# A change to a kernel

A Trainium2 kernel in raw Bass. Each change is traced through the code before it is run; then its result is given, and at the end why.

## The inputs

From the reference program:

~~~python
kernel_name = 'mk_rec_standalone_d1_rec_r8_b88c2e'
~~~

The reference program's inputs, by name, type and shape:

~~~text
r_user: int32 [2048, 1]
r_item: int32 [2048, 3]
r_rec_his: int32 [2048, 200, 3]
L0_rec_table_user: float32 [6250, 64]
L0_rec_table_i1: float32 [1000, 32]
L0_rec_table_i2: float32 [1000, 32]
L0_rec_table_i3: float32 [1000, 32]
L0_rec_w_att1: float32 [36, 384]
L0_rec_b_att1: float32 [36]
L0_rec_w_att2: float32 [1, 36]
L0_rec_b_att2: float32 [1]
L0_rec_w1: float32 [200, 256]
L0_rec_b1: float32 [200]
L0_rec_a1: float32 [200]
L0_rec_g1: float32 [200]
L0_rec_be1: float32 [200]
L0_rec_w2: float32 [80, 200]
L0_rec_b2: float32 [80]
L0_rec_a2: float32 [80]
L0_rec_g2: float32 [80]
L0_rec_be2: float32 [80]
L0_rec_w3: float32 [1, 80]
L0_rec_b3: float32 [1]
~~~

## The kernel

This version passes the check below. Parts that the changes do not touch are left out, as marked.

~~~python
from contextlib import ExitStack
import concourse.bass as bass
from concourse import mybir
F32 = mybir.dt.float32
BF16 = mybir.dt.bfloat16
I32 = mybir.dt.int32
U32 = mybir.dt.uint32
ALU = mybir.AluOpType
ACT = mybir.ActivationFunctionType
AX = mybir.AxisListType
FEAT = (1, 2, 0)
def build(nc, r_user, r_item, r_his, table_user, table_i1, table_i2, table_i3, w_att1, b_att1,
          w_att2, b_att2, w1, b1, a1, g1, be1, w2, b2, a2, g2, be2, w3, b3, out):
    B, HIST, NF = r_his.shape
    V, D = table_i1.shape
    VU, DU = table_user.shape
    HID = w_att1.shape[0]
    H1, H2 = w1.shape[0], w2.shape[0]
    tables = (table_i1, table_i2, table_i3)
    E = NF * D
    EPS = 1e-8
    ROUND = 1.5 * 2.0 ** 23
    POS = HIST // 2
    POSP = 112
    HI, LO = 40, 25
    MID = LO // 2
    FAR = 2.0 ** 100
    HB = 8
    LP = LO + 1
    HJ, U, W = HB + NF * HI, NF * LP, NF * LO
    TILE, HALF = 128, 64
    TILES = B // TILE
    STEPS = 16
    SLOTS = 32
    PER = 16
    RING = 6
    MH = H1 // 2
    ROUNDS = ((0, 4), (4, 8), (8, 12), (12, 16), (16, 19), (19, 22), (22, 25))
    NR = len(ROUNDS)
    assert HI * LO == V and HJ <= 128 and STEPS * 8 == TILE and 2 * POS == HIST
    with ExitStack() as ctx:
        def sb(name, shape, dt=F32):
            return ctx.enter_context(nc.sbuf_tensor(name, shape, dt))
        def pb(name, shape, dt=F32):
            return ctx.enter_context(nc.psum_tensor(name, shape, dt))
        def sem(name):
            return ctx.enter_context(nc.semaphore(name))
        scoretab_flat = sb("scoretab", [128, 2 * NF * HALF * 3 * LO], BF16)
        scoretab = scoretab_flat[:, :].rearrange("p (h j b k v) -> p h j b k v", h=2, j=NF, b=HALF, k=3)
        scores_flat = sb("scores_b", [HJ, TILE * 3 * LO], BF16)
        scores_b = scores_flat[:, :].rearrange("p (b k v) -> p b k v", k=3, v=LO)
        wsum_ring = sb("wsum_ring", [128, 2, W, TILE // 4])
        weightsum = sb("weightsum", [128, 4, LO, TILE // 4])
        onehot_hi = sb("onehot_hi", [POSP, RING, PER, HJ], BF16)
        onehot_lo = sb("onehot_lo", [POS, 2, PER, NF, LP], BF16)
        scaled_lo = sb("scaled_lo", [POS, 2, PER, 3, U], BF16)
# ... lines 57 to 61 left out
        parts = sb("parts", [POS, 2, PER, 3, 2], BF16)
# ... lines 63 to 78 left out
        table_blk = sb("table_blk", [HJ, LO, NF, D])
# ... lines 80 to 94 left out
        vcol = sb("vcol", [E, 2])
        browseT = sb("browseT", [E, TILE])
        userT = sb("userT", [DU, TILE])
        weights_flat = weightsum[:, :, :, :].rearrange("p w l b -> p (w l b)")
        w1_rows = weights_flat[0:MH, 0:2 * (2 * E + DU)].rearrange("p (m k) -> p m k", m=2)
        wa = weights_flat[0:HID, 2048:2048 + 4 * E].rearrange("p (a j e) -> p a j e", a=4, j=NF)
        wd = weights_flat[0:HID + 1, 2560:2560 + E + 1]
        w2col = weights_flat[0:HID + 1, 2688:2688 + E + 1]
        w1T = sb("w1T", [E, 3, 2, MH])
# ... lines 104 to 110 left out
        x1_rows = nc.dram_tensor("x1_rows", [MH, 2, B], F32).ap()
# ... lines 112 to 116 left out
        tail1 = scoretab_flat[0:MH, :].bitcast(F32)
        gate1 = tail1[:, 0:2 * B].rearrange("p (m b) -> p m b", m=2)
        norm1 = tail1[:, 2 * B:4 * B].rearrange("p (m b) -> p m b", m=2)
        tail2 = wsum_ring[0:H2, :, :, :].rearrange("p a u b -> p (a u b)")
        x2, gate2 = tail2[:, 0:B], tail2[:, B:2 * B]
        norm2 = weightsum[0:H2, :, :, :].rearrange("p a l b -> p (a l b)")[:, 0:B]
        sel = pb("sel", [128, 4, 512])
        wsum_ps = pb("wsum_ps", [128, 2, 512])
        acc = pb("acc", [128, 512])
        misc = pb("misc", [128, 512])
# ... lines 127 to 159 left out
        scaled_ready = sem("scaled_ready")
        wsum_full = sem("wsum_full")
        wsum_copied = sem("wsum_copied")
        scoretab_zero = sem("scoretab_zero")
        scoretab_clear = sem("scoretab_clear")
        scoretab_in = [sem(f"scoretab_in{c}") for c in range(5)]
        weightsum_in = sem("weightsum_in")
        split_full = sem("split_full")
        split_copied = sem("split_copied")
        task_full = sem("task_full")
        task_copied = sem("task_copied")
# ... lines 171 to 181 left out
        out_done = sem("out_done")
        def hi_first(j):
            return HB + j * HI
        def ring_slot(n):
            return n % 5 if n < STEPS - 1 else RING - 1
        def sums_before(k, n):
            return 2 * k - (8 if 5 <= n < STEPS - 1 else 10 if n < 5 else 2 * STEPS - 2)
        def ring_used(k, n):
            return not isinstance(k, int) or sums_before(k, n) > 0
        prologue = (["attw"] + [("tableT", i) for i in range(7)] + [("digit", 1, 0), ("digit", 0, 0), "item", "query",
                                                                    "w1T", "w1uT", "w2T"])
        DIGITS0 = prologue.index(("digit", 0, 0)) + 1
        ITEM0 = prologue.index("item") + 1
        QUERY0 = prologue.index("query") + 1
        def bank(seq):
            b = sel[:, seq % 4, :] if isinstance(seq, int) and seq < len(prologue) else misc[:, :]
            return b, b.bitcast(BF16)
        def split_bank(first, r):
            banks = [acc[:, :], misc[:, :], wsum_ps[:, 0, :]] + [sel[:, i, :] for i in range(4)]
            n = ROUNDS[r][1] - ROUNDS[r][0]
            return (banks[r] if first else acc[:, :])[:, 0:n * TILE].rearrange("p (b l) -> p b l", l=n)
        FIN = ["finish", "layer1"]
        PARTS = 7
        FIN_SLOT = 9
        EVERY = {0: "item", 1: "query", 2: ("digit", 1, 1), 3: ("digit", 0, 1), FIN_SLOT + PARTS - 1: "finish",
                 FIN_SLOT + PARTS: "layer1", 19: "userT", 20: ("digit", 1, 0), 21: ("digit", 0, 0)}
        IN_FIRST = {s: w for s, w in EVERY.items() if w not in FIN}
        IN_LAST = {s: w for s, w in EVERY.items() if w not in ("item", "query", ("digit", 1, 0), ("digit", 0, 0))}
        def tasks_of(t):
            if isinstance(t, int) and t == 0:
                return IN_FIRST
            return IN_LAST if isinstance(t, int) and t == TILES - 1 else EVERY
        def tasks_start(t):
            if isinstance(t, int) and t == 0:
                return len(prologue)
            return (t - 1) * len(EVERY) + (len(prologue) + len(IN_FIRST))
        def task_before(t, slot):
            return tasks_start(t) + sorted(tasks_of(t)).index(slot)
        LAST_FIN = tasks_start(TILES - 1) + len(IN_LAST)
        ROWS = (0, 16, 32, 64, 96, 128)
        CHUNKS = len(ROWS) - 1
        split_at = {}
        for r, (l0, l1) in enumerate(ROUNDS):
            for piece in ("all", 1, 2):
                split_at[7 + len(split_at)] = (r, piece)
        SPLIT_DONE = 3 * NR
        LAG = 5
        AHEAD = 2
        N_SMALL = 2 * NF + 1 + 3 + 8
        EARLY = 3
        RUN = 7
# ... lines 233 to 236 left out
        def _(sp):
            def await_ge(signal, value):
                sp.wait_ge(signal, value)
                if not isinstance(value, int):
                    sp.sem_inc(sp_passed, 1)
# ... lines 242 to 261 left out
            def load_rows(h):
                await_ge(digits_b_ready, 2 * h)
                sp.dma_start(raw[:, :], his_rows[bass.ds(h * 2 * HALF, 2 * HALF), :]).then_inc(raw_in, 16)
            def turn_hi(t, n):
                k = t * STEPS + n
                await_ge(hi_ready, k + 1)
                await_ge(lo_rows_ready, k + 1)
                if not (isinstance(k, int) and k < 4):
                    await_ge(sel_full, 2 * k - 6)
                sp.dma_start(hiT[:, n % 4, 0:PER * POSP].rearrange("p (g l) -> p g l", g=PER),
                             onehot_hi[:, ring_slot(n), :, :].rearrange("p g h -> p (g h)"), transpose=True
                             ).then_inc(hiT_in[n % 4], 16)
            def place_scores(t, c):
                await_ge(split_copied, SPLIT_DONE * (t + 1))
                b0, b1 = ROWS[c], ROWS[c + 1]
                if isinstance(t, int) and t == 0:
                    sp.wait_ge(scoretab_zero, b0 // HALF + 1)
                else:
                    await_ge(sel_full, SLOTS * t - (SLOTS - b1 // 4))
                hb, rows = b0 // HALF, slice(b0 % HALF, b0 % HALF + b1 - b0)
                for j in range(NF):
                    r = slice(hi_first(j), hi_first(j) + HI)
                    sp.dma_start(scoretab[r, hb, j, rows, :, :].rearrange("p b k v -> p (b k v)"),
                                 scores_b[r, b0:b1, :, :].rearrange("p b k v -> p (b k v)")
                                 ).then_inc(scoretab_in[c], 16)
            def keep_x1(t):
                await_ge(task_copied, task_before(t + 1, FIN_SLOT + PARTS) + 1)
                sp.dma_start(x1_rows[:, :, bass.ds(t * TILE, TILE)], x1_tile[:, :, :]).then_inc(x1_out, 16)
            def tile(t, last=False):
                for n in range(STEPS):
                    if n == 14 and not last:
                        place_scores(t + 1, 0)
                    if n + AHEAD < STEPS:
                        turn_hi(t, n + AHEAD)
                    elif not last:
                        turn_hi(t + 1, n + AHEAD - STEPS)
                    if n < 2:
                        place_scores(t, 3 + n)
                    if n in (2, 9) and not last:
                        load_rows(2 * t + 2 + n // 9)
                    if n == 11 and not last and not (isinstance(t, int) and t == 0):
                        keep_x1(t - 1)
                    if n == 11 and last:
                        sp.wait_ge(x1_out, 16 * (TILES - 2))
                        sp.wait_ge(scoretab_in[CHUNKS - 1], TILES * NF * 16)
                        sp.dma_start(x1[:, :, 0:(TILES - 2) * TILE], x1_rows[:, :, 0:(TILES - 2) * TILE]).then_inc(x1_in, 16)
                    if n >= 14 and not last:
                        place_scores(t + 1, n - 13)
# ... lines 310 to 322 left out
        def _(pool):
            n_step = [0]
            def await_ge(signal, value):
                pool.wait_ge(signal, value)
                if not isinstance(value, int):
                    pool.sem_inc(pool_passed, 1)
            def chain(ins):
                n_step[0] += 1
                ins.then_inc(pool_step, 1)
                pool.wait_ge(pool_step, n_step[0])
            def copy_item_ids(t, made):
                pool.tensor_copy(ids_now[:, 0:NF], ids_u[:, bass.ds(t, 1), 0:NF].rearrange("p o f -> p (o f)")
                                 ).then_inc(ids_ready, 1)
                await_ge(ids_ready, made)
            def gather_items(features):
                for j in features:
                    pool.indirect_dma_start(out=item_rows[:, j, :], out_offset=None, in_=tables[FEAT[j]],
                                            in_offset=bass.IndirectOffsetOnAxis(ap=ids_now[:, j:j + 1], axis=0)
                                            ).then_inc(item_rows_in, 16)
            def gather_users(t, made):
                pool.tensor_copy(ids_now[:, NF:NF + 1], ids_u[:, bass.ds(t, 1), NF:NF + 1].rearrange("p o f -> p (o f)")
                                 ).then_inc(ids_ready, 1)
                await_ge(ids_ready, made)
                pool.indirect_dma_start(out=user_rows[:, :], out_offset=None, in_=table_user,
                                        in_offset=bass.IndirectOffsetOnAxis(ap=ids_now[:, NF:NF + 1], axis=0)
                                        ).then_inc(user_rows_in, 16)
# ... lines 349 to 351 left out
                def twice(ap):
                    return ap.unsqueeze(2).to_broadcast([POS, PER, 2])
# ... lines 354 to 370 left out
            def step(t, n, last=False):
                split(t, n)
                if n == 1 and not last:
                    await_ge(task_full, task_before(t, 0) + 1)
                    copy_item_ids(t + 2, 2 * t + 3)
                    gather_items((0,))
                if n == 2 and not last:
                    gather_items((1, 2))
                if n == 3:
                    if not (isinstance(t, int) and t == 0):
                        await_ge(task_full, tasks_start(t) - 2)
                    gather_users(t, 2 * t + (3 if last else 4))
            chain(pool.memset(identf[:, :], 0.0))
            chain(pool.affine_select(out=identf[:, :], in_=identf[:, :], compare_op=ALU.not_equal, fill=1.0,
# ... lines 385 to 421 left out
        def _(pe):
            def await_ge(signal, value):
                pe.wait_ge(signal, value)
                if not isinstance(value, int):
                    pe.sem_inc(pe_passed, 1)
            def hi_columns(s4, g):
                return onehot_hi[0:POS, s4, g, :]
            def read_scores(t, s):
                k = t * SLOTS + s
                if s % 2 == 0:
                    pe.wait_ge(hiT_in[s // 2 % 4], 16 * (t * (STEPS // 4) + s // 8 + 1))
                if 4 * s in ROWS:
                    pe.wait_ge(scoretab_in[ROWS.index(4 * s)], (t + 1) * (NF * 16))
                if not (isinstance(k, int) and k < 2):
                    pe.wait_ge(score_ready, k - 1)
                for c in range(8):
                    b = (s % 16) * 4 + c // 2
                    o = sel[:, 2 * (s % 2) + c // 4, (c % 4) * W:(c % 4 + 1) * W].rearrange("p (j v) -> p j v", j=NF)
                    g = (s % 2) * 8 + c
                    rows = hiT[0:HJ, s // 2 % 4, g * POSP:g * POSP + 128]
                    for i in range(3):
                        mm = pe.matmul(o, rows, scoretab[0:HJ, s // 16, :, b, i, :],
                                       start=(i == 0), stop=(i == 2))
                mm.then_inc(sel_full, 1)
            def add_scores(t, s):
                k = t * SLOTS + s
                n = s // 2
                pe.wait_ge(scaled_ready, t * STEPS + n + 1)
                if not (isinstance(k, int) and k < 2):
                    pe.wait_ge(wsum_copied, k - 1)
                for b in range(4):
                    for i in range(6):
                        g = (s % 2) * 8 + 2 * b + i // 3
                        mm = pe.matmul(wsum_ps[:, s % 2, b * W:(b + 1) * W].rearrange("p (j v) -> p j v", j=NF),
                                       hi_columns(ring_slot(n), g),
                                       scaled_lo[:, n % 2, g, i % 3, :].rearrange("p (j v) -> p j v", j=NF)[:, :, 0:LO],
                                       start=(i == 0), stop=(i == 5))
                mm.then_inc(wsum_full, 1)
# ... lines 460 to 475 left out
            def task(what, seq, t, part=0, parts_n=1):
                def share(items):
                    return items[part * len(items) // parts_n:(part + 1) * len(items) // parts_n]
# ... lines 479 to 514 left out
                elif name == "digit":
                    hb, kind = what[2], what[1]
                    await_ge(digits_b_ready, (t * 2 + hb) * 2 + 2 - kind)
                    src = digits_b[:, kind, :].rearrange("p (l f) -> p f l", f=NF)
                    for j in range(NF):
# ... lines 520 to 525 left out
                    if isinstance(t, int) and t == 0:
                        await_ge(mapq_ready, 1)
                    mm = pe.matmul(misc[0:E + 1, 0:TILE], mapq[:, :], item_now[:, :], start=True, stop=True)
                elif name == "finish":
                    if part == 0:
                        await_ge(weightsum_in, (t + 1) * (4 * NF * 16))
                    for lo in share(range(LO)):
                        mm = pe.matmul(misc[0:E, 0:TILE].rearrange("p (w b) -> p w b", w=4),
                                       table_blk[:, lo, :, :].rearrange("p j e -> p (j e)"),
                                       weightsum[0:HJ, :, lo, :], start=(lo == 0), stop=(lo == LO - 1))
                elif name == "userT":
                    await_ge(user_rows_in, (t + 1) * 16)
                    mm = pe.transpose(misc[0:DU, 0:TILE], user_rows[:, :], identf[:, :])
                elif name == "layer1":
                    items = item_prev[:, :]
                    if isinstance(t, int) and t >= TILES - 2:
                        items = item_last[:, :] if t == TILES - 2 else item_now[0:E, :]
                    for m in range(2):
                        o = misc[0:MH, m * TILE:(m + 1) * TILE]
                        pe.matmul(o, w1T[:, 0, m, :], items, start=True, stop=False)
                        pe.matmul(o, w1T[:, 1, m, :], browseT[:, :], start=False, stop=False)
                        mm = pe.matmul(o, w1T[0:DU, 2, m, :], userT[:, :], start=False, stop=True)
                if part == parts_n - 1:
                    mm.then_inc(task_full, 1)
            def slot(t, s, last=False):
                read_scores(t, s)
                here = tasks_of(t)
                if FIN_SLOT <= s < FIN_SLOT + PARTS:
                    end = FIN_SLOT + PARTS - 1
                    if end in here:
                        task("finish", task_before(t, end), t - 1, s - FIN_SLOT, PARTS)
                elif s in here:
                    what = here[s]
                    of = t
                    if what in ("item", "query", ("digit", 1, 0), ("digit", 0, 0)):
                        of = t + 1
                    elif what == "layer1":
                        of = t - 1
                    task(what, task_before(t, s), of)
                if s >= LAG:
                    add_scores(t, s - LAG)
                elif not (isinstance(t, int) and t == 0):
                    add_scores(t - 1, s - LAG + SLOTS)
                if s in split_at and not last:
                    r, piece = split_at[s]
                    if r == 0 and piece == "first":
                        await_ge(task_copied, task_before(t, 1) + 1)
                    split_piece(r, piece, SPLIT_DONE * (t + 1) + (3 * r + (piece if piece in (1, 2) else 0)))
            pe.wait_ge(const_ready, 1)
# ... lines 575 to 610 left out
        def _(act):
# ... lines 612 to 629 left out
                act.dma_start(par2[:, i:i + 1], v.rearrange("(p o) -> p o", o=1)).then_inc(small_in, 16)
                n_small += 1
            assert n_small == N_SMALL
            def copy_sums(t, s):
                act.wait_ge(wsum_full, t * SLOTS + s + 1)
                k = t * 4 + s // 8
                if s % 8 == 0 and not (isinstance(k, int) and k < 2):
                    act.wait_ge(weightsum_in, NF * 16 * (k - 1))
                act.activation(wsum_ring[:, (s // 8) % 2, :, 4 * (s % 8):4 * (s % 8) + 4]
                               .rearrange("p u b -> p b u"),
                               wsum_ps[:, s % 2, 0:4 * W].rearrange("p (b u) -> p b u", b=4), ACT.Copy
                               ).then_inc(wsum_copied, 1)
            def split_copy(r, stage, full, first=False):
                act.wait_ge(split_full, full)
                act.activation(scores_b[:, :, stage, slice(*ROUNDS[r])], split_bank(first, r), ACT.Copy
                               ).then_inc(split_copied, 1)
            def task(what, seq, t):
                misc, misc_b = bank(seq)
                act.wait_ge(task_full, seq + 1)
                name = what if isinstance(what, str) else what[0]
                if name == "attw":
                    act.activation(vcol[:, :], misc[0:E, 0:2], ACT.Copy).then_inc(vcol_ready, 1)
                    act.activation(mapq[0:E, E:E + 1], misc[0:E, 0:1], ACT.Copy)
                    ins = act.activation(mapq[E:E + 1, :], misc[E:E + 1, 2:E + 3], ACT.Copy)
                elif name == "tableT":
                    i = what[1]
                    w = min(4, LO - 4 * i)
                    ins = act.activation(tableT[0:E, 4 * i:4 * i + w, :].rearrange("p l h -> p (l h)"),
                                         misc[0:E, 0:w * HJ], ACT.Copy)
                elif name == "w1T":
                    ins = act.activation(w1T[:, 0:2, :, :].rearrange("p g m h -> p (g m h)"), misc[0:E, 0:4 * MH], ACT.Copy)
                elif name == "w1uT":
                    ins = act.activation(w1T[0:DU, 2, :, :].rearrange("p m h -> p (m h)"), misc[0:DU, 0:2 * MH], ACT.Copy)
                elif name == "w2T":
                    ins = act.activation(w2T[:, :, :].rearrange("p m h -> p (m h)"), misc[0:MH, 0:2 * H2], ACT.Copy)
                elif name == "digit":
                    kind, hb = what[1], what[2]
                    if not (isinstance(t, int) and t == 0):
                        if kind == 1:
                            act.wait_ge(hi_ready, (t - 1) * STEPS + 8 * hb + 8)
                        else:
                            act.wait_ge(lo_ready, (t - 1) * STEPS + 8 * hb + 8)
                    src = misc_b[0:POS, 0:2 * NF * HALF]
                    ins = act.activation(digits[:, hb, kind, :, :, :].rearrange("p g j d -> p j g d"),
                                         src.rearrange("p (j g) -> p j g", j=NF).unsqueeze(3)
                                         .to_broadcast([POS, NF, 2 * HALF, 2]), ACT.Copy)
                elif name == "item":
                    if not (isinstance(t, int) and t <= 1):
                        act.activation(item_prev[:, :], item_last[:, :], ACT.Copy).then_inc(item_kept, 1)
                        act.wait_ge(item_kept, 2 * t - 2)
                    if not (isinstance(t, int) and t == 0):
                        act.activation(item_last[:, :], item_now[0:E, :], ACT.Copy).then_inc(item_kept, 1)
                        act.wait_ge(item_kept, 2 * t - 1)
                    ins = act.activation(item_now[0:E, :], misc[0:E, 0:TILE], ACT.Copy)
                elif name == "query":
                    ins = act.activation(queryT[:, :], misc[0:E + 1, 0:TILE], ACT.Copy)
                elif name == "finish":
                    ins = act.activation(browseT[:, :], misc[0:E, 0:TILE], ACT.Copy)
                elif name == "userT":
                    ins = act.activation(userT[:, :], misc[0:DU, 0:TILE], ACT.Copy)
                elif name == "layer1":
                    direct = isinstance(t, int) and t >= TILES - 2
                    if direct:
                        act.wait_ge(scoretab_in[CHUNKS - 1], TILES * NF * 16)
                    for m in range(2):
                        o = x1[:, m, t * TILE:(t + 1) * TILE] if direct else x1_tile[:, m, :]
                        ins = act.activation(o, misc[0:MH, m * TILE:(m + 1) * TILE], ACT.Identity, bias=par1[:, 0, m:m + 1])
                ins.then_inc(task_copied, 1)
            def collect_sums(t, w, j):
                k = 4 * t + w
                if j == 0:
                    act.wait_ge(wsum_copied, 8 * k + 8)
                    if not (isinstance(k, int) and k < 1):
                        act.wait_ge(weightsum_in, NF * 16 * k)
                    if w == 0 and not (isinstance(t, int) and t == 0):
                        act.wait_ge(task_full, task_before(t, FIN_SLOT + PARTS - 1) + 1)
                r = slice(hi_first(j) if j else 0, hi_first(j) + HI)
                act.dma_start(weightsum[r, w, :, :].rearrange("p l b -> p (l b)"),
                              wsum_ring[r, w % 2, j * LO:(j + 1) * LO, :].rearrange("p l b -> p (l b)")
                              ).then_inc(weightsum_in, 16)
            def scale_raw(h):
                act.wait_ge(raw_in, 16 * (h + 1))
                act.activation(raw_f[:, :], raw[:, :], ACT.Identity, bias=offset[:, :], scale=1.0 / LO
                               ).then_inc(raw_f_ready, 1)
            def lo_rows(t, n):
                k = t * STEPS + n
                hb, g0 = n // 8, (n % 8) * PER
                if n in (0, 8):
                    if isinstance(t, int) and t == 0 and n == 0:
                        act.wait_ge(task_copied, DIGITS0)
                    elif n == 0:
                        act.wait_ge(task_copied, tasks_start(t))
                    else:
                        act.wait_ge(task_copied, task_before(t, 3) + 1)
                if ring_used(k, n):
                    act.wait_ge(wsum_full, sums_before(k, n))
                low = digits[:, hb, 0, g0:g0 + PER, :, 0]
                rows = onehot_hi[0:POS, ring_slot(n), :, 1:1 + 2 * NF].rearrange("p g (j i) -> p g j i", i=2)
                act.activation(rows[:, :, :, 0], low, ACT.Identity, bias=centre[:, :])
                act.activation(rows[:, :, :, 1], low, ACT.Square, bias=centre[:, :]).then_inc(lo_rows_ready, 1)
            def slot(t, s, last=False):
                here = tasks_of(t)
                if s in here:
                    what = here[s]
                    of = t
                    if what in ("item", "query", ("digit", 1, 0), ("digit", 0, 0)):
                        of = t + 1
                    elif what in FIN:
                        of = t - 1
                    task(what, task_before(t, s), of)
                if s >= LAG:
                    copy_sums(t, s - LAG)
                elif not (isinstance(t, int) and t == 0):
                    copy_sums(t - 1, s - LAG + SLOTS)
                ahead = s // 2 + AHEAD
                if s % 2 == 0 and ahead < STEPS:
                    lo_rows(t, ahead)
                elif s % 2 == 0 and not last:
                    lo_rows(t + 1, ahead - STEPS)
                if s in (4, 5, 6) and not (isinstance(t, int) and t == 0):
                    collect_sums(t - 1, 3, s - 4)
                for w, first in enumerate((16, 20, 28)):
                    if first <= s < first + NF:
                        collect_sums(t, w, s - first)
                if s in (8, 23) and not last:
                    scale_raw(2 * t + 2 + s // 23)
                if s == SLOTS - 2 and not last and not (isinstance(t, int) and t == 0):
                    act.wait_ge(x1_out, 16 * t)
                if s in split_at and split_at[s][1] != "first" and not last:
                    r, piece = split_at[s]
                    stage = piece if piece in (1, 2) else 0
                    if r == 0 and stage == 0:
                        for c in range(CHUNKS):
                            act.wait_ge(scoretab_in[c], (t + 1) * (NF * 16))
                    split_copy(r, stage, SPLIT_DONE * (t + 1) + (3 * r + stage + 1))
# ... lines 765 to 783 left out
            for s in range(SLOTS):
                slot(TILES - 1, s, last=True)
            for s in range(SLOTS - LAG, SLOTS):
                copy_sums(TILES - 1, s)
            for j in range(NF):
                collect_sums(TILES - 1, 3, j)
            for i, what in enumerate(FIN):
                task(what, LAST_FIN + i, TILES - 1)
            act.wait_ge(dve_tail, 1)
# ... lines 793 to 808 left out
            for q in range(4):
                c = slice(q * 512, (q + 1) * 512)
                act.activation(gate2[:, c], x2[:, c], ACT.Sigmoid, bias=dice[0:H2, 2, 4:5], scale=dice[0:H2, 2, 3:4])
                act.activation(norm2[:, c], x2[:, c], ACT.Identity, bias=dice[0:H2, 2, 4:5],
                               scale=dice[0:H2, 2, 3:4]).then_inc(gate_ready, 1)
            for q in range(4):
                act.wait_ge(head_full, 4 + q + 1)
# ... lines 816 to 818 left out
        def _(dve):
            def onehot_high(t, n):
                k = t * STEPS + n
                hb, g0 = n // 8, (n % 8) * PER
                if n == 0:
                    dve.wait_ge(task_copied, DIGITS0 - 1 if isinstance(t, int) and t == 0 else tasks_start(t) - 1)
                elif n == 8:
                    dve.wait_ge(task_copied, task_before(t, 2) + 1)
                if ring_used(k, n):
                    dve.wait_ge(wsum_full, sums_before(k, n))
                dve.tensor_tensor(onehot_hi[0:POS, ring_slot(n), :, HB:].rearrange("p g (j v d) -> p g j v d", j=NF, d=2),
                                  digits[:, hb, 1, g0:g0 + PER, :, :].unsqueeze(3)
                                  .to_broadcast([POS, PER, NF, HI // 2, 2]),
                                  iota_hi[:, :].rearrange("p (v d) -> p v d", d=2).unsqueeze(1).unsqueeze(1)
                                  .to_broadcast([POS, PER, NF, HI // 2, 2]),
                                  ALU.is_equal).then_inc(hi_ready, 1)
            def onehot_low(t, n):
                k = t * STEPS + n
                hb, g0 = n // 8, (n % 8) * PER
                if n == 0:
                    dve.wait_ge(task_copied, DIGITS0 if isinstance(t, int) and t == 0 else tasks_start(t))
                elif n == 8:
                    dve.wait_ge(task_copied, task_before(t, 3) + 1)
                if not (isinstance(k, int) and k < 2):
                    dve.wait_ge(scaled_ready, k - 1)
                dve.tensor_tensor(onehot_lo[:, n % 2, :, :, :].rearrange("p q j (v d) -> p (q j) v d", d=2),
                                  digits[:, hb, 0, g0:g0 + PER, :, :].rearrange("p g j d -> p (g j) d").unsqueeze(2)
                                  .to_broadcast([POS, PER * NF, LP // 2, 2]),
                                  iota_lo[:, :].rearrange("p (v d) -> p v d", d=2).unsqueeze(1)
                                  .to_broadcast([POS, PER * NF, LP // 2, 2]),
                                  ALU.is_equal).then_inc(lo_ready, 1)
            def pick(t, s):
                k = t * SLOTS + s
                n = s // 2
                g0 = (s % 2) * 8
                dve.wait_ge(sel_full, k + 1)
                dve.tensor_reduce(score_j[:, n % 2, g0:g0 + 8, :].rearrange("p (q c) j -> p q (c j)", q=2),
                                  sel[0:POS, 2 * (s % 2):2 * (s % 2) + 2, 0:4 * W].rearrange("p q (c v) -> p q c v", v=LO),
                                  AX.X, ALU.max).then_inc(score_ready, 1)
# ... lines 858 to 958 left out
            def chain(ins):
                tail_n[0] += 1
                ins.then_inc(dve_tail_pre, 1)
                dve.wait_ge(dve_tail_pre, tail_n[0])
            def moments(x, rows, m0, m1, q0):
                for m in range(m0, m1):
                    for q in range(q0, 4):
                        ins = dve.bn_stats(stats[0:rows, m, q, :], x(m)[:, q * 512:(q + 1) * 512])
                chain(ins)
                for m in range(m0, m1):
                    ins = dve.bn_aggr(mv[0:rows, m, :], stats[0:rows, m, :, :].rearrange("p q s -> p (q s)"))
                chain(ins)
                dve.tensor_scalar(dice[0:rows, m0:m1, 0], mv[0:rows, m0:m1, 1], float(B) / (B - 1), EPS,
                                  ALU.mult, ALU.add).then_inc(dve_tail, 1)
            def affine(rows, m0, m1, gamma, beta, alpha):
                d = dice[0:rows, m0:m1, :]
                dve.tensor_scalar(d[:, :, 5], alpha, -1.0, 1.0, ALU.mult, ALU.add)
                chain(dve.reciprocal(d[:, :, 2], d[:, :, 1]))
                chain(dve.tensor_tensor(d[:, :, 3], d[:, :, 2], gamma, ALU.mult))
                chain(dve.tensor_tensor(d[:, :, 6], mv[0:rows, m0:m1, 0], d[:, :, 3], ALU.mult))
                dve.tensor_tensor(d[:, :, 4], beta, d[:, :, 6], ALU.subtract).then_inc(dve_tail, 1)
# ... lines 980 to 999 left out
_INS = ['r_user', 'r_item', 'r_rec_his', 'L0_rec_table_user', 'L0_rec_table_i1', 'L0_rec_table_i2',
# ... lines 1001 to 1003 left out
def kernel(**inputs):
# ... lines 1005 to 1009 left out
    for name in _INS:
        a = np.ascontiguousarray(inputs[name])
        arrays[f"in_{name}_dram"] = a
        args.append(nc.dram_tensor(f"in_{name}_dram", a.shape, mybir.dt.from_np(a.dtype), kind="ExternalInput").ap())
    rows = inputs["r_user"].shape[0]
    out = nc.dram_tensor("out_0_dram", (rows,), F32, kind="ExternalOutput").ap()
# ... lines 1016 to 1019 left out
~~~

## The check

Each version is built for the chip and then run in the instruction-level simulator with its race detector on. The run must end, and the outputs must be finite and agree with the reference within bounds. A version can fail by a data race, a semaphore race, a deadlock, NaN or inf, wrong values, a read of memory that it has not written, or a refusal by the build. The simulator fills memory that was never written with NaN and refuses most reads of bytes that still belong to an earlier tile.

## Change 1, to the kernel above

~~~diff
--- before.py
+++ after.py
@@ -33,7 +33,7 @@
     STEPS = 16
     SLOTS = 32
     PER = 16
-    RING = 6
+    RING = 8
     MH = H1 // 2
     ROUNDS = ((0, 4), (4, 8), (8, 12), (12, 16), (16, 19), (19, 22), (22, 25))
     NR = len(ROUNDS)
@@ -49,8 +49,7 @@
         scoretab = scoretab_flat[:, :].rearrange("p (h j b k v) -> p h j b k v", h=2, j=NF, b=HALF, k=3)
         scores_flat = sb("scores_b", [HJ, TILE * 3 * LO], BF16)
         scores_b = scores_flat[:, :].rearrange("p (b k v) -> p b k v", k=3, v=LO)
-        wsum_ring = sb("wsum_ring", [128, 2, W, TILE // 4])
-        weightsum = sb("weightsum", [128, 4, LO, TILE // 4])
+        weightsum = sb("weightsum", [128, LO, TILE])
         onehot_hi = sb("onehot_hi", [POSP, RING, PER, HJ], BF16)
         onehot_lo = sb("onehot_lo", [POS, 2, PER, NF, LP], BF16)
         scaled_lo = sb("scaled_lo", [POS, 2, PER, 3, U], BF16)
@@ -95,7 +94,7 @@
         vcol = sb("vcol", [E, 2])
         browseT = sb("browseT", [E, TILE])
         userT = sb("userT", [DU, TILE])
-        weights_flat = weightsum[:, :, :, :].rearrange("p w l b -> p (w l b)")
+        weights_flat = weightsum[:, :, :].rearrange("p l b -> p (l b)")
         w1_rows = weights_flat[0:MH, 0:2 * (2 * E + DU)].rearrange("p (m k) -> p m k", m=2)
         wa = weights_flat[0:HID, 2048:2048 + 4 * E].rearrange("p (a j e) -> p a j e", a=4, j=NF)
         wd = weights_flat[0:HID + 1, 2560:2560 + E + 1]
@@ -117,9 +116,9 @@
         tail1 = scoretab_flat[0:MH, :].bitcast(F32)
         gate1 = tail1[:, 0:2 * B].rearrange("p (m b) -> p m b", m=2)
         norm1 = tail1[:, 2 * B:4 * B].rearrange("p (m b) -> p m b", m=2)
-        tail2 = wsum_ring[0:H2, :, :, :].rearrange("p a u b -> p (a u b)")
+        tail2 = onehot_hi[0:H2, :, :, :].rearrange("p r g h -> p (r g h)").bitcast(F32)
         x2, gate2 = tail2[:, 0:B], tail2[:, B:2 * B]
-        norm2 = weightsum[0:H2, :, :, :].rearrange("p a l b -> p (a l b)")[:, 0:B]
+        norm2 = weightsum[0:H2, :, :].rearrange("p l b -> p (l b)")[:, 0:B]
         sel = pb("sel", [128, 4, 512])
         wsum_ps = pb("wsum_ps", [128, 2, 512])
         acc = pb("acc", [128, 512])
@@ -160,10 +159,10 @@
         scaled_ready = sem("scaled_ready")
         wsum_full = sem("wsum_full")
         wsum_copied = sem("wsum_copied")
+        sums_step = sem("sums_step")
         scoretab_zero = sem("scoretab_zero")
         scoretab_clear = sem("scoretab_clear")
         scoretab_in = [sem(f"scoretab_in{c}") for c in range(5)]
-        weightsum_in = sem("weightsum_in")
         split_full = sem("split_full")
         split_copied = sem("split_copied")
         task_full = sem("task_full")
@@ -183,11 +182,11 @@
         def hi_first(j):
             return HB + j * HI
         def ring_slot(n):
-            return n % 5 if n < STEPS - 1 else RING - 1
-        def sums_before(k, n):
-            return 2 * k - (8 if 5 <= n < STEPS - 1 else 10 if n < 5 else 2 * STEPS - 2)
-        def ring_used(k, n):
-            return not isinstance(k, int) or sums_before(k, n) > 0
+            return n % RING
+        def sums_before(k):
+            return 2 * (k - RING + 1)
+        def ring_used(k):
+            return not isinstance(k, int) or k >= RING
         prologue = (["attw"] + [("tableT", i) for i in range(7)] + [("digit", 1, 0), ("digit", 0, 0), "item", "query",
                                                                     "w1T", "w1uT", "w2T"])
         DIGITS0 = prologue.index(("digit", 0, 0)) + 1
@@ -200,11 +199,12 @@
             banks = [acc[:, :], misc[:, :], wsum_ps[:, 0, :]] + [sel[:, i, :] for i in range(4)]
             n = ROUNDS[r][1] - ROUNDS[r][0]
             return (banks[r] if first else acc[:, :])[:, 0:n * TILE].rearrange("p (b l) -> p b l", l=n)
-        FIN = ["finish", "layer1"]
-        PARTS = 7
-        FIN_SLOT = 9
-        EVERY = {0: "item", 1: "query", 2: ("digit", 1, 1), 3: ("digit", 0, 1), FIN_SLOT + PARTS - 1: "finish",
-                 FIN_SLOT + PARTS: "layer1", 19: "userT", 20: ("digit", 1, 0), 21: ("digit", 0, 0)}
+        FIN = ["finish_b", "layer1"]
+        SPANS = {"finish_b": (6, 9), "layer1": (15, 3), "finish_a": (27, 5)}
+        LAST = {what: first + parts - 1 for what, (first, parts) in SPANS.items()}
+        EVERY = {0: "item", 1: "query", 2: ("digit", 1, 1), 3: ("digit", 0, 1), LAST["finish_b"]: "finish_b",
+                 LAST["layer1"]: "layer1", 19: "userT", 20: ("digit", 1, 0), 21: ("digit", 0, 0),
+                 LAST["finish_a"]: "finish_a"}
         IN_FIRST = {s: w for s, w in EVERY.items() if w not in FIN}
         IN_LAST = {s: w for s, w in EVERY.items() if w not in ("item", "query", ("digit", 1, 0), ("digit", 0, 0))}
         def tasks_of(t):
@@ -217,6 +217,12 @@
             return (t - 1) * len(EVERY) + (len(prologue) + len(IN_FIRST))
         def task_before(t, slot):
             return tasks_start(t) + sorted(tasks_of(t)).index(slot)
+        def digits_copied(t, kind, hb):
+            if hb:
+                return task_before(t, 3 - kind) + 1
+            if isinstance(t, int) and t == 0:
+                return DIGITS0 - kind
+            return task_before(t - 1, 21 - kind) + 1
         LAST_FIN = tasks_start(TILES - 1) + len(IN_LAST)
         ROWS = (0, 16, 32, 64, 96, 128)
         CHUNKS = len(ROWS) - 1
@@ -226,7 +232,7 @@
                 split_at[7 + len(split_at)] = (r, piece)
         SPLIT_DONE = 3 * NR
         LAG = 5
-        AHEAD = 2
+        AHEAD = 3
         N_SMALL = 2 * NF + 1 + 3 + 8
         EARLY = 3
         RUN = 7
@@ -285,7 +291,7 @@
                                  scores_b[r, b0:b1, :, :].rearrange("p b k v -> p (b k v)")
                                  ).then_inc(scoretab_in[c], 16)
             def keep_x1(t):
-                await_ge(task_copied, task_before(t + 1, FIN_SLOT + PARTS) + 1)
+                await_ge(task_copied, task_before(t + 1, LAST["layer1"]) + 1)
                 sp.dma_start(x1_rows[:, :, bass.ds(t * TILE, TILE)], x1_tile[:, :, :]).then_inc(x1_out, 16)
             def tile(t, last=False):
                 for n in range(STEPS):
@@ -378,7 +384,7 @@
                     gather_items((1, 2))
                 if n == 3:
                     if not (isinstance(t, int) and t == 0):
-                        await_ge(task_full, tasks_start(t) - 2)
+                        await_ge(task_full, task_before(t - 1, 19) + 1)
                     gather_users(t, 2 * t + (3 if last else 4))
             chain(pool.memset(identf[:, :], 0.0))
             chain(pool.affine_select(out=identf[:, :], in_=identf[:, :], compare_op=ALU.not_equal, fill=1.0,
@@ -526,13 +532,14 @@
                     if isinstance(t, int) and t == 0:
                         await_ge(mapq_ready, 1)
                     mm = pe.matmul(misc[0:E + 1, 0:TILE], mapq[:, :], item_now[:, :], start=True, stop=True)
-                elif name == "finish":
+                elif name in ("finish_a", "finish_b"):
+                    half = 0 if name == "finish_a" else 1
                     if part == 0:
-                        await_ge(weightsum_in, (t + 1) * (4 * NF * 16))
+                        await_ge(wsum_copied, t * SLOTS + (half + 1) * (SLOTS // 2))
                     for lo in share(range(LO)):
-                        mm = pe.matmul(misc[0:E, 0:TILE].rearrange("p (w b) -> p w b", w=4),
-                                       table_blk[:, lo, :, :].rearrange("p j e -> p (j e)"),
-                                       weightsum[0:HJ, :, lo, :], start=(lo == 0), stop=(lo == LO - 1))
+                        mm = pe.matmul(misc[0:E, 0:HALF], table_blk[:, lo, :, :].rearrange("p j e -> p (j e)"),
+                                       weightsum[0:HJ, lo, half * HALF:(half + 1) * HALF],
+                                       start=(lo == 0), stop=(lo == LO - 1))
                 elif name == "userT":
                     await_ge(user_rows_in, (t + 1) * 16)
                     mm = pe.transpose(misc[0:DU, 0:TILE], user_rows[:, :], identf[:, :])
@@ -540,27 +547,30 @@
                     items = item_prev[:, :]
                     if isinstance(t, int) and t >= TILES - 2:
                         items = item_last[:, :] if t == TILES - 2 else item_now[0:E, :]
-                    for m in range(2):
+                    for m, g in share([(m, g) for m in range(2) for g in range(3)]):
                         o = misc[0:MH, m * TILE:(m + 1) * TILE]
-                        pe.matmul(o, w1T[:, 0, m, :], items, start=True, stop=False)
-                        pe.matmul(o, w1T[:, 1, m, :], browseT[:, :], start=False, stop=False)
-                        mm = pe.matmul(o, w1T[0:DU, 2, m, :], userT[:, :], start=False, stop=True)
+                        if g == 0:
+                            mm = pe.matmul(o, w1T[:, 0, m, :], items, start=True, stop=False)
+                        elif g == 1:
+                            mm = pe.matmul(o, w1T[:, 1, m, :], browseT[:, :], start=False, stop=False)
+                        else:
+                            mm = pe.matmul(o, w1T[0:DU, 2, m, :], userT[:, :], start=False, stop=True)
                 if part == parts_n - 1:
                     mm.then_inc(task_full, 1)
             def slot(t, s, last=False):
                 read_scores(t, s)
                 here = tasks_of(t)
-                if FIN_SLOT <= s < FIN_SLOT + PARTS:
-                    end = FIN_SLOT + PARTS - 1
-                    if end in here:
-                        task("finish", task_before(t, end), t - 1, s - FIN_SLOT, PARTS)
+                spread = [what for what, (first, parts) in SPANS.items() if first <= s < first + parts]
+                if spread:
+                    what, = spread
+                    first, parts = SPANS[what]
+                    if LAST[what] in here:
+                        task(what, task_before(t, LAST[what]), t - 1 if what in FIN else t, s - first, parts)
                 elif s in here:
                     what = here[s]
                     of = t
                     if what in ("item", "query", ("digit", 1, 0), ("digit", 0, 0)):
                         of = t + 1
-                    elif what == "layer1":
-                        of = t - 1
                     task(what, task_before(t, s), of)
                 if s >= LAG:
                     add_scores(t, s - LAG)
@@ -630,15 +640,20 @@
                 act.dma_start(par2[:, i:i + 1], v.rearrange("(p o) -> p o", o=1)).then_inc(small_in, 16)
                 n_small += 1
             assert n_small == N_SMALL
-            def copy_sums(t, s):
-                act.wait_ge(wsum_full, t * SLOTS + s + 1)
-                k = t * 4 + s // 8
-                if s % 8 == 0 and not (isinstance(k, int) and k < 2):
-                    act.wait_ge(weightsum_in, NF * 16 * (k - 1))
-                act.activation(wsum_ring[:, (s // 8) % 2, :, 4 * (s % 8):4 * (s % 8) + 4]
-                               .rearrange("p u b -> p b u"),
-                               wsum_ps[:, s % 2, 0:4 * W].rearrange("p (b u) -> p b u", b=4), ACT.Copy
-                               ).then_inc(wsum_copied, 1)
+            def copy_sums(t, s, half):
+                k = t * SLOTS + s
+                def diagonal(j, p0, p1):
+                    return act.activation(weightsum[p0:p1, :, 4 * s:4 * s + 4].rearrange("p l b -> p b l"),
+                                          wsum_ps[p0:p1, s % 2, 0:4 * W].rearrange("p (b j l) -> p b j l", b=4, j=NF)
+                                          [:, :, j, :], ACT.Copy)
+                if half == 0:
+                    act.wait_ge(wsum_full, k + 1)
+                    diagonal(2, 64, 128).then_inc(sums_step, 1)
+                    diagonal(1, 32, 64).then_inc(sums_step, 1)
+                else:
+                    act.wait_ge(sums_step, 2 * k + 2)
+                    diagonal(1, 64, hi_first(2))
+                    diagonal(0, 0, hi_first(1)).then_inc(wsum_copied, 1)
             def split_copy(r, stage, full, first=False):
                 act.wait_ge(split_full, full)
                 act.activation(scores_b[:, :, stage, slice(*ROUNDS[r])], split_bank(first, r), ACT.Copy
@@ -683,8 +698,9 @@
                     ins = act.activation(item_now[0:E, :], misc[0:E, 0:TILE], ACT.Copy)
                 elif name == "query":
                     ins = act.activation(queryT[:, :], misc[0:E + 1, 0:TILE], ACT.Copy)
-                elif name == "finish":
-                    ins = act.activation(browseT[:, :], misc[0:E, 0:TILE], ACT.Copy)
+                elif name in ("finish_a", "finish_b"):
+                    b0 = 0 if name == "finish_a" else HALF
+                    ins = act.activation(browseT[:, b0:b0 + HALF], misc[0:E, 0:HALF], ACT.Copy)
                 elif name == "userT":
                     ins = act.activation(userT[:, :], misc[0:DU, 0:TILE], ACT.Copy)
                 elif name == "layer1":
@@ -695,18 +711,6 @@
                         o = x1[:, m, t * TILE:(t + 1) * TILE] if direct else x1_tile[:, m, :]
                         ins = act.activation(o, misc[0:MH, m * TILE:(m + 1) * TILE], ACT.Identity, bias=par1[:, 0, m:m + 1])
                 ins.then_inc(task_copied, 1)
-            def collect_sums(t, w, j):
-                k = 4 * t + w
-                if j == 0:
-                    act.wait_ge(wsum_copied, 8 * k + 8)
-                    if not (isinstance(k, int) and k < 1):
-                        act.wait_ge(weightsum_in, NF * 16 * k)
-                    if w == 0 and not (isinstance(t, int) and t == 0):
-                        act.wait_ge(task_full, task_before(t, FIN_SLOT + PARTS - 1) + 1)
-                r = slice(hi_first(j) if j else 0, hi_first(j) + HI)
-                act.dma_start(weightsum[r, w, :, :].rearrange("p l b -> p (l b)"),
-                              wsum_ring[r, w % 2, j * LO:(j + 1) * LO, :].rearrange("p l b -> p (l b)")
-                              ).then_inc(weightsum_in, 16)
             def scale_raw(h):
                 act.wait_ge(raw_in, 16 * (h + 1))
                 act.activation(raw_f[:, :], raw[:, :], ACT.Identity, bias=offset[:, :], scale=1.0 / LO
@@ -715,14 +719,9 @@
                 k = t * STEPS + n
                 hb, g0 = n // 8, (n % 8) * PER
                 if n in (0, 8):
-                    if isinstance(t, int) and t == 0 and n == 0:
-                        act.wait_ge(task_copied, DIGITS0)
-                    elif n == 0:
-                        act.wait_ge(task_copied, tasks_start(t))
-                    else:
-                        act.wait_ge(task_copied, task_before(t, 3) + 1)
-                if ring_used(k, n):
-                    act.wait_ge(wsum_full, sums_before(k, n))
+                    act.wait_ge(task_copied, digits_copied(t, 0, hb))
+                if ring_used(k):
+                    act.wait_ge(wsum_full, sums_before(k))
                 low = digits[:, hb, 0, g0:g0 + PER, :, 0]
                 rows = onehot_hi[0:POS, ring_slot(n), :, 1:1 + 2 * NF].rearrange("p g (j i) -> p g j i", i=2)
                 act.activation(rows[:, :, :, 0], low, ACT.Identity, bias=centre[:, :])
@@ -737,20 +736,17 @@
                     elif what in FIN:
                         of = t - 1
                     task(what, task_before(t, s), of)
-                if s >= LAG:
-                    copy_sums(t, s - LAG)
-                elif not (isinstance(t, int) and t == 0):
-                    copy_sums(t - 1, s - LAG + SLOTS)
+                late = s >= LAG or not (isinstance(t, int) and t == 0)
+                summed = (t, s - LAG) if s >= LAG else (t - 1, s - LAG + SLOTS)
+                if late:
+                    copy_sums(*summed, 0)
                 ahead = s // 2 + AHEAD
                 if s % 2 == 0 and ahead < STEPS:
                     lo_rows(t, ahead)
                 elif s % 2 == 0 and not last:
                     lo_rows(t + 1, ahead - STEPS)
-                if s in (4, 5, 6) and not (isinstance(t, int) and t == 0):
-                    collect_sums(t - 1, 3, s - 4)
-                for w, first in enumerate((16, 20, 28)):
-                    if first <= s < first + NF:
-                        collect_sums(t, w, s - first)
+                if late:
+                    copy_sums(*summed, 1)
                 if s in (8, 23) and not last:
                     scale_raw(2 * t + 2 + s // 23)
                 if s == SLOTS - 2 and not last and not (isinstance(t, int) and t == 0):
@@ -784,9 +780,8 @@
             for s in range(SLOTS):
                 slot(TILES - 1, s, last=True)
             for s in range(SLOTS - LAG, SLOTS):
-                copy_sums(TILES - 1, s)
-            for j in range(NF):
-                collect_sums(TILES - 1, 3, j)
+                for half in range(2):
+                    copy_sums(TILES - 1, s, half)
             for i, what in enumerate(FIN):
                 task(what, LAST_FIN + i, TILES - 1)
             act.wait_ge(dve_tail, 1)
@@ -820,12 +815,10 @@
             def onehot_high(t, n):
                 k = t * STEPS + n
                 hb, g0 = n // 8, (n % 8) * PER
-                if n == 0:
-                    dve.wait_ge(task_copied, DIGITS0 - 1 if isinstance(t, int) and t == 0 else tasks_start(t) - 1)
-                elif n == 8:
-                    dve.wait_ge(task_copied, task_before(t, 2) + 1)
-                if ring_used(k, n):
-                    dve.wait_ge(wsum_full, sums_before(k, n))
+                if n in (0, 8):
+                    dve.wait_ge(task_copied, digits_copied(t, 1, hb))
+                if ring_used(k):
+                    dve.wait_ge(wsum_full, sums_before(k))
                 dve.tensor_tensor(onehot_hi[0:POS, ring_slot(n), :, HB:].rearrange("p g (j v d) -> p g j v d", j=NF, d=2),
                                   digits[:, hb, 1, g0:g0 + PER, :, :].unsqueeze(3)
                                   .to_broadcast([POS, PER, NF, HI // 2, 2]),
@@ -835,10 +828,8 @@
             def onehot_low(t, n):
                 k = t * STEPS + n
                 hb, g0 = n // 8, (n % 8) * PER
-                if n == 0:
-                    dve.wait_ge(task_copied, DIGITS0 if isinstance(t, int) and t == 0 else tasks_start(t))
-                elif n == 8:
-                    dve.wait_ge(task_copied, task_before(t, 3) + 1)
+                if n in (0, 8):
+                    dve.wait_ge(task_copied, digits_copied(t, 0, hb))
                 if not (isinstance(k, int) and k < 2):
                     dve.wait_ge(scaled_ready, k - 1)
                 dve.tensor_tensor(onehot_lo[:, n % 2, :, :, :].rearrange("p q j (v d) -> p (q j) v d", d=2),
~~~

### Trace

1. Hunks in order.
 - `RING` 6 to 8: `onehot_hi` has eight slots.
 - `wsum_ring` goes; `weightsum` becomes [128, LO, TILE]; `weights_flat` and `norm2` follow, and `tail2` (x2, gate2) moves onto `onehot_hi`.
 - Semaphore `sums_step` is added and `weightsum_in` removed.
 - `ring_slot`, `sums_before` and `ring_used` are rewritten.
 - "finish" splits into `finish_a` (slots 27–31) and `finish_b` (6–14); layer1 spreads over 15–17. `digits_copied` is new; AHEAD goes 2 to 3.
 - `keep_x1`, `gather_users`, the PE task and slot, ACT `copy_sums`, browseT halves, the removal of `collect_sums`, and the `lo_rows` and DVE waits follow.

2. Space and aliases. `wsum_ring` frees 2·75·32·4 = 19200 bytes per partition, and `onehot_hi` grows by 2·16·128·2 = 8192, so the total shrinks. `weightsum` is still 25·128 = 3200 floats, and the highest use of `weights_flat`, near 2688+E+1, is as before. The four-way loop of 512 columns gives B = 2048. `tail2` has 8·16·128/2 = 8192 floats against 2B = 4096. `norm2` needs 2048 of 3200.

3. Ring. Step k reuses the slot of k−8, whose `add_scores` indices end at 2(k−8)+1, a count of 2k−14. `2 * (k - RING + 1)` is 2k−14. First use k=8 gives 2; k=16 gives 18. Sixteen steps are two turns of eight, so n % 8 equals k % 8. Does the transpose DMA still read the slot? PE waits `hiT_in` in `read_scores` before the matching `add_scores`, so `wsum_full` covers it.

4. AHEAD = 3. `turn_hi` uses `hiT[n % 4]` and waits `sel_full` ≥ 2k−6, all reads of step k−4. At SP step K, k = K+3 gives 2K, the reads before that step, so no cycle forms. At n=12 SP turns step 15; at n=13 it turns step 0 of the next tile; only at n=14 does `place_scores` wait for split copies that ACT makes through slot 27. PE slots 28–31 need steps 14 and 15, already turned. In ACT, `lo_rows` at slot 2K waits `wsum_full` 2K−8, while the preceding half 0 of `copy_sums` has already waited 2K−4. The start-up loops are left out.

5. Task numbering. EVERY has slots 0, 1, 2, 3, 14, 17, 19, 20, 21, 31, ten tasks. IN_FIRST drops 14 and 17: eight. The prologue is 15, so `tasks_start(1)` = 23. Is a symbolic t−1 that equals 0 miscounted by EVERY? `tasks_start` gives 13, and slot 21 has index 8: 13+8+1 = 22. The true first tile gives 15+6+1 = 22. Slot 20 gives 21 both ways; slot 19 gives 20 both ways. The two missing tasks precede these slots, so the counts agree. IN_LAST has 2, 3, 14, 17, 19, 31: six, and the tail FIN tasks follow.

6. `digits_copied`. hb=1 maps kind 1 to slot 2 and kind 0 to slot 3; hb=0 maps kind 1 to slot 20 and kind 0 to slot 21 of t−1. For ACT, `lo_rows(t+1, 0)` comes at s=26, after its own slot-21 copy. `onehot_high(t+1, 0)` needs slot 20. The digit copy still waits `hi_ready` or `lo_ready` for the old tile's half before overwriting.

7. `copy_sums` diagonals, k = t·32+s. Half 0 writes rows 64–127 with j=2 and 32–63 with j=1. Half 1 rewrites 64–87 with j=1 and 0–47 with j=0. Final rows: 0–47 j0, 48–87 j1, 88–127 j2, which matches hi_first 8, 48, 88. Do the overlapping writes race? `act.wait_ge(sums_step, 2 * k + 2)` stands between; two increments per k make the values exact: 2 at k=0, 66 at k=32. Shapes are [p, 4, 25] on both sides, fp32 in PSUM to fp32 in SBUF; starts are 0, 32 and 64.

8. The j=1 copy of rows 64–87 carries no increment. Can PE overwrite its bank early? The next instruction on ACT holds `wsum_copied`, and the Trainium skill's PSUM page states that ScalarE's queue is strict FIFO and that engine-attached updates fire on completion. `lo_rows` also signals only its second activation, though it is the queue order that matters here. PE index k waits `wsum_copied` ≥ k−1, all copies through k−2, the same bank's last user.

9. `weightsum` reuse. `finish_a` reads columns 0–63 in slots 27–31 after `wsum_copied` ≥ 32t+16, made at ACT slot 20. `copy_sums(t+1, 0)` waits for `add_scores(t+1, 0)` at PE slot 5 of the next tile, behind `finish_a`. `finish_b` reads 64–127 in slots 6–14 after 32(t+1), made at ACT slot 4. Columns 64 on are rewritten at s=16, PE slot 21. The waits lost with `collect_sums` are thus replaced by PE order (the tensor page says matmuls complete in program order). In tile 0, ACT now writes over the prologue weights from slot 5, but `wsum_full` ≥ 1 follows PE's prologue.

10. `misc` and its groups. `finish_b` holds it for 6–14, layer1 for 15–17, userT at 19, digits at 20 and 21, `finish_a` 27–31, item at 0. Nothing else falls inside a span; split rounds in the loop use `acc`. Shares: 25/9 and 25/5 cover all lo with start and stop at the ends. Layer1 deals six matmuls in pairs: (0,0)(0,1), (0,2)(1,0), (1,1)(1,2). Does the start of m=1 break m=0? m=0 has already stopped. The head of the PE task is partly left out.

11. browseT halves: `finish_a` of t writes 0–63 at slot 31, `finish_b` writes 64–127 at slot 14 of t+1, layer1 reads both at 15–17. The previous layer1 is at slot 17 of t, before `finish_a`. ACT's slot 31 wait on `task_full` needs PE slot 31, which needs sums only through earlier indices: `add_scores(t,25)` at slot 30 wants `wsum_copied` 24 of that tile. No cycle.

12. `gather_users` waits the userT count of t−1; `keep_x1` at SP n=11 (slot 22) follows layer1 at 17, and ACT's `x1_out` wait at slot 30 precedes the next overwrite.

13. `tail2` on `onehot_hi`: the last transpose reads are covered by `hiT_in`, then PE; PE's last `add_scores` reads precede the tail tasks. The writer of x2 is left out, as is the initial fill of the two added slots' padding rows and columns; neither printed line points at a fault.

14. Weighing: no fault follows from the printed lines. The riskiest new access is the overlapping diagonal writes, closed by `act.wait_ge(sums_step, 2 * k + 2)`. The forecast is a pass, with residual doubt on hidden start-up loops and slot initialisation.

Verdict before the run: it passes the check (chance of passing: 82 in 100).

### Result

The version passed the check.

## Why change 1 passed

A near version failed with a data race:

~~~text
RaceCondition: Single-core race (core 0)
WRITE(weightsum) without proper synchronization with prior op WRITE(weightsum) which is Activation instruction #77, but this WRITE is only synchronized with Activation instructions through #71.
Prior Instruction I-19639 : ACT Activation wait:S[wsum_full]>=1 out=[dt.float32@weightsum_set+204800:[[3200, 64], [1, 4], [128, 25]]] in=[dt.float32@wsum_ps_set+65586:[[1024, 64], [75, 4], [1, 25]], 0, 1, 0] func=ActivationFunctionType.Copy 
Current Instruction I-19641 : ACT Activation out=[dt.float32@weightsum_set+204800:[[3200, 24], [1, 4], [128, 25]]] in=[dt.float32@wsum_ps_set+65561:[[1024, 24], [75, 4], [1, 25]], 0, 1, 0] func=ActivationFunctionType.Copy 
~~~

From that version to this one (the hunks that bear on the fault; one other is left out):

~~~diff
--- before.py
+++ after.py
@@ -160,4 +160,5 @@
         wsum_full = sem("wsum_full")
         wsum_copied = sem("wsum_copied")
+        sums_step = sem("sums_step")
         scoretab_zero = sem("scoretab_zero")
         scoretab_clear = sem("scoretab_clear")
@@ -640,11 +641,18 @@
                 n_small += 1
             assert n_small == N_SMALL
-            def copy_sums(t, s):
-                act.wait_ge(wsum_full, t * SLOTS + s + 1)
-                for j, p0, p1 in ((2, 64, 128), (1, 32, 64), (1, 64, hi_first(2)), (0, 0, hi_first(1))):
-                    ins = act.activation(weightsum[p0:p1, :, 4 * s:4 * s + 4].rearrange("p l b -> p b l"),
-                                         wsum_ps[p0:p1, s % 2, 0:4 * W].rearrange("p (b j l) -> p b j l", b=4, j=NF)[:, :, j, :],
-                                         ACT.Copy)
-                ins.then_inc(wsum_copied, 1)
+            def copy_sums(t, s, half):
+                k = t * SLOTS + s
+                def diagonal(j, p0, p1):
+                    return act.activation(weightsum[p0:p1, :, 4 * s:4 * s + 4].rearrange("p l b -> p b l"),
+                                          wsum_ps[p0:p1, s % 2, 0:4 * W].rearrange("p (b j l) -> p b j l", b=4, j=NF)
+                                          [:, :, j, :], ACT.Copy)
+                if half == 0:
+                    act.wait_ge(wsum_full, k + 1)
+                    diagonal(2, 64, 128).then_inc(sums_step, 1)
+                    diagonal(1, 32, 64).then_inc(sums_step, 1)
+                else:
+                    act.wait_ge(sums_step, 2 * k + 2)
+                    diagonal(1, 64, hi_first(2))
+                    diagonal(0, 0, hi_first(1)).then_inc(wsum_copied, 1)
             def split_copy(r, stage, full, first=False):
                 act.wait_ge(split_full, full)
@@ -729,8 +737,8 @@
                         of = t - 1
                     task(what, task_before(t, s), of)
-                if s >= LAG:
-                    copy_sums(t, s - LAG)
-                elif not (isinstance(t, int) and t == 0):
-                    copy_sums(t - 1, s - LAG + SLOTS)
+                late = s >= LAG or not (isinstance(t, int) and t == 0)
+                summed = (t, s - LAG) if s >= LAG else (t - 1, s - LAG + SLOTS)
+                if late:
+                    copy_sums(*summed, 0)
                 ahead = s // 2 + AHEAD
                 if s % 2 == 0 and ahead < STEPS:
@@ -738,4 +746,6 @@
                 elif s % 2 == 0 and not last:
                     lo_rows(t + 1, ahead - STEPS)
+                if late:
+                    copy_sums(*summed, 1)
                 if s in (8, 23) and not last:
                     scale_raw(2 * t + 2 + s // 23)
~~~

The weak spot is the new `copy_sums`, which writes some `weightsum` bytes twice. In half 0, `diagonal(2, 64, 128)` fills rows 64–127 and `diagonal(1, 32, 64)` fills rows 32–63. Half 1 then rewrites rows 64–87 with j=1 and writes rows 0–47 with j=0, of which rows 32–47 for the second time.

`act.wait_ge(sums_step, 2 * k + 2)` keeps it right. Each k adds exactly two, so the value is reached only after both half 0 copies have signalled.

The near version issued the four activations back to back, with one `then_inc(wsum_copied, 1)` on the last. Its message names the pair. I-19639 writes 64 rows from 204800 = 64·3200, reading column 50 (j=2). I-19641 writes 24 rows from the same address, reading column 25 (j=1). The second was synchronized only through #71, while the first is #77. Rows 32–47 form a second unordered pair there, not named by the message.

The deciding rule, from the message: two overlapping writes by separate ACT instructions need a wait or an explicit drain between them; queue order is not enough. The Trainium skill calls ScalarE's queue strict FIFO, yet its VectorE page reports stale reads when a same-engine read-after-write has no semaphore. It does not settle whether ACT's overlapping writes could land out of order on a chip; not run.

The trace in hindsight. Step 7 decided it: it found both overlaps, rows 64–87 and 32–47, and closed them with `2 * k + 2`, giving 2 at k=0 and 66 at k=32, as recounted. The near version confirms step 14's choice of riskiest access.

Step 10's task head, step 13's writer of x2 and slot fill, and step 4's start-up loops rested on left-out lines. The pass settles those doubts for the simulator. Step 2 compared only the free size of `tail2`; `onehot_hi` has `POSP` = 112 rows where `wsum_ring` had 128. The pass shows that H2 fits.

To carry over. When a change replaces row-exact DMA copies by engine copies that start at 0, 32 or 64 and overwrite one another's rows, list each overlapping pair and find the semaphore wait or explicit drain between them, even on one engine.
